# A change to a kernel

A Trainium2 kernel in Tile for eight cores. Each change is traced through the code before it is run; then its result is given, and at the end why.

## The inputs

From the reference program:

~~~python
kernel_name = 'mk_xattn_ffn_d2_seqx_r8_12bbb5'
~~~

The reference program's inputs, by name, type and shape, before any split over the cores:

~~~text
x: bfloat16 [4, 512, 128]
ctx_1024: bfloat16 [4, 32, 128]
L0_xattn_ln_m_g: bfloat16 [128]
L0_xattn_ln_m_b: bfloat16 [128]
L0_xattn_ln_l_g: bfloat16 [128]
L0_xattn_ln_l_b: bfloat16 [128]
L0_xattn_Wq: bfloat16 [128, 1024]
L0_xattn_Wkv: bfloat16 [128, 2048]
L0_xattn_Wout: bfloat16 [1024, 128]
L0_ffn_router_w: bfloat16 [128, 8]
L0_ffn_router_b: bfloat16 [8]
L0_ffn_w1: bfloat16 [8, 128, 1024]
L0_ffn_w2: bfloat16 [8, 512, 128]
L1_xattn_w_q: bfloat16 [128, 128]
L1_xattn_w_kv: bfloat16 [128, 16]
L1_xattn_w_concat: bfloat16 [128, 128]
L1_ffn_Wr: bfloat16 [128, 8]
L1_ffn_Wg: bfloat16 [8, 128, 256]
L1_ffn_Wu: bfloat16 [8, 128, 256]
L1_ffn_Wd: bfloat16 [8, 256, 128]
~~~

## The kernel

This version passes the check below.

~~~python
import concourse.bass as bass
import concourse.tile as tile
from concourse import mybir
F32 = mybir.dt.float32
F16 = mybir.dt.float16
BF16 = mybir.dt.bfloat16
ALU = mybir.AluOpType
ACTF = mybir.ActivationFunctionType
AX = mybir.AxisListType
PSUM = bass.MemoryType.PSUM
EPS = 1e-5
H = 16
def input_shard_spec():
    return {
        "x": (("core_a", "core_b"), None, None),
        "ctx_1024": (("core_a", "core_b"), None, None),
    }
def bc(ap, axis, shape):
    return ap.unsqueeze(axis).to_broadcast(shape)
def kernel(tc, ins, outs):
    nc = tc.nc
    V, S, G, T = nc.vector, nc.scalar, nc.gpsimd, nc.tensor
    x, ctx = ins["x"], ins["ctx_1024"]
    out = outs[0]
    with tc.tile_pool(name="w", bufs=1) as wp, \
         tc.tile_pool(name="act", bufs=1) as ap_, \
         tc.tile_pool(name="wk", bufs=2) as wk, \
         tc.tile_pool(name="ps", bufs=1, space=PSUM) as ps_:
        def pst(tag, dt=F32, n=None):
            n = n or (1024 if tag == "s" else 512)
            return ps_.tile([128, n], dt, name="ps_" + tag, tag=tag, bufs={"s": 2, "m": 2, "f": 1, "y": 1}[tag])
        xb = ap_.tile([128, 4, 128], BF16, name="xb")
        nc.sync.dma_start(out=xb[:].rearrange("p (h j) d -> p h j d", h=2),
                          in_=x[0].rearrange("(h p j) d -> p h j d", h=2, j=2))
        gbr = [wp.tile([2, 128], BF16, name="gbr%d" % i) for i in range(2)]
        gbn = ["ln_l_g", "ln_l_b", "ln_m_g", "ln_m_b"]
        wq = wp.tile([128, 1024], BF16, name="wq")
        wkv = wp.tile([128, 2048], BF16, name="wkv")
        cb = ap_.tile([32, 128], BF16, name="cb")
        def ld_gb(eng, i):
            eng.dma_start(out=gbr[i // 2][i % 2:i % 2 + 1, :], in_=ins["L0_xattn_" + gbn[i]][:].unsqueeze(0))
        ld_gb(nc.scalar, 0)
        ld_gb(nc.scalar, 1)
        nc.scalar.dma_start(out=wkv[:, 0:1024], in_=ins["L0_xattn_Wkv"][:, 0:1024])
        nc.sync.dma_start(out=wq[:], in_=ins["L0_xattn_Wq"][:, :])
        ld_gb(nc.sync, 2)
        ld_gb(nc.sync, 3)
        nc.sync.dma_start(out=cb[:], in_=ctx[0])
        nc.sync.dma_start(out=wkv[:, 1024:2048], in_=ins["L0_xattn_Wkv"][:, 1024:2048])
        wo = wp.tile([128, 8, 128], BF16, name="wo")
        nc.sync.dma_start(out=wo[:], in_=ins["L0_xattn_Wout"].rearrange("(c p) d -> p c d", p=128))
        par = nc.sync.partition_id() % 2
        xob = ap_.tile([128, 2, 128], BF16, name="xob")
        nc.sync.dma_start(out=xob[:], in_=x[0, bass.ds(par * 256, 256), :].rearrange("(p j) d -> p j d", j=2))
        l1kv = wp.tile([128, 16], BF16, name="l1kv")
        nc.sync.dma_start(out=l1kv[:], in_=ins["L1_xattn_w_kv"][:, :])
        l1q = wp.tile([128, 128], BF16, name="l1q")
        nc.sync.dma_start(out=l1q[:], in_=ins["L1_xattn_w_q"][:, :])
        l1o = wp.tile([128, 128], BF16, name="l1o")
        nc.sync.dma_start(out=l1o[:], in_=ins["L1_xattn_w_concat"][:, :])
        rw0 = wp.tile([128, 8], BF16, name="rw0")
        nc.sync.dma_start(out=rw0[:], in_=ins["L0_ffn_router_w"][:, :])
        rb0 = wp.tile([128, 8], BF16, name="rb0")
        nc.sync.dma_start(out=rb0[:], in_=ins["L0_ffn_router_b"][:].partition_broadcast(128))
        w1 = wp.tile([128, 8, 2, 128, 4], BF16, name="w1")
        for e in range(0, 8, 2):
            nc.sync.dma_start(out=w1[:, e:e + 2].rearrange("p e t q c -> p e (t q c)"),
                              in_=ins["L0_ffn_w1"][e:e + 2].rearrange("e p f -> p e f"))
        w2 = wp.tile([128, 8, 4, 128], BF16, name="w2")
        for e in range(0, 8, 4):
            nc.sync.dma_start(out=w2[:, e:e + 4].rearrange("p e c d -> p e (c d)"),
                              in_=ins["L0_ffn_w2"][e:e + 4].rearrange("e (p c) d -> p e (c d)", c=4))
        rwf = wp.tile([128, 2, 8], F32, name="rwf")
        rw1 = wp.tile([128, 8], BF16, name="rw1")
        nc.sync.dma_start(out=rw1[:], in_=ins["L1_ffn_Wr"][:, :])
        wg = wp.tile([128, 8, 128, 2], BF16, name="wg")
        nc.sync.dma_start(out=wg[:].rearrange("p e q c -> p e (q c)"), in_=ins["L1_ffn_Wg"].rearrange("e p f -> p e f"))
        wu = wp.tile([128, 8, 128, 2], BF16, name="wu")
        nc.sync.dma_start(out=wu[:].rearrange("p e q c -> p e (q c)"), in_=ins["L1_ffn_Wu"].rearrange("e p f -> p e f"))
        wd = wp.tile([128, 8, 2, 128], BF16, name="wd")
        nc.sync.dma_start(out=wd[:].rearrange("p e c d -> p e (c d)"),
                          in_=ins["L1_ffn_Wd"].rearrange("e (p c) d -> p e (c d)", c=2))
        warm = wp.tile([128, 512], F16, name="warm")
        V.memset(warm[:], 0.0)
        act0 = wp.tile([128, 1], F32, name="act0")
        S.activation(out=act0[:], in_=warm[:, 0:1], func=ACTF.Exp)
        idf = wp.tile([128, 128], F32, name="idf")
        G.memset(idf[:], 0.0)
        mhalf = wp.tile([128, 4], F32, name="mhalf")
        G.memset(mhalf[:], -0.5)
        G.affine_select(out=idf[:], in_=idf[:], compare_op=ALU.not_equal, fill=1.0, base=0,
                        pattern=[[-1, 128]], channel_multiplier=1)
        pwm = pst("f")
        def dummy(k, n=512):
            for i in range(k):
                T.matmul(pwm[:, 0:n], lhsT=warm[:, 0:128], rhs=warm[:, 0:n], start=True, stop=True)
        idb = wp.tile([128, 128], BF16, name="idb")
        qT = ap_.tile([128, 8, 256], F16, name="qT")
        kc = ap_.tile([128, 8, 4, 32], F16, name="kc")
        vx = ap_.tile([128, 4, 16, 65], F16, name="vx")
        vc = ap_.tile([128, 2, 2, 4, 65], F16, name="vc")
        def ln_stats(src, P, n, eps, name, mul=None):
            st = wk.tile([P, n, 6], F32, name="st" + name)
            mv = wk.tile([P, n, 2], F32, name="mv" + name)
            for i in range(n):
                V.bn_stats(st[:, i, :], src[:, i, :])
            for i in range(n):
                V.bn_aggr(mv[:, i, :], st[:, i, :])
            rs = wk.tile([P, n], F32, name="rs" + name)
            ve = wk.tile([P, n], F32, name="ve" + name)
            if mul is None:
                V.tensor_scalar(ve[:], mv[:, :, 1], eps, None, op0=ALU.add)
            else:
                V.tensor_scalar(ve[:], mv[:, :, 1], eps, mul, op0=ALU.add, op1=ALU.mult)
            G.tensor_tensor(out=rs[:], in0=ve[:], in1=mhalf[0:P, 0:n], op=ALU.pow)
            return mv, rs
        def ln_apply(dst, src, mv, rs, i):
            V.tensor_scalar(dst, src, mv[:, i, 0:1], rs[:, i:i + 1], op0=ALU.subtract, op1=ALU.mult)
        gbf = wp.tile([128, 4], F32, name="gbf")
        latT = ap_.tile([128, 512], F16, name="latT")
        def gb_cols(i):
            pgb = pst("m")
            T.matmul(pgb[:, 0:2], lhsT=gbr[i][:], rhs=idb[0:2, 0:2], start=True, stop=True)
            V.tensor_copy(gbf[:, 2 * i:2 * i + 2], pgb[:, 0:2])
        def latents():
            stx = []
            dummy(8)
            for h in range(2):
                stx.append(ln_stats(xb[:, 2 * h:2 * h + 2], 128, 2, EPS * EPS / (1.0 + EPS), "x%d" % h, 1.0 + EPS))
            V.tensor_copy(idb[:], idf[:])
            gb_cols(0)
            dummy(2)
            for h in range(2):
                pt = pst("s")
                for j in range(2):
                    zt = wk.tile([128, 128], F32, name="zt", bufs=4)
                    ln_apply(zt[:], xb[:, 2 * h + j, :], stx[h][0], stx[h][1], j)
                    T.transpose(pt[:, j * 128:(j + 1) * 128], zt[:], idf[:])
                dummy(1 + h)
                S.activation(out=latT[:, h * 256:(h + 1) * 256], in_=pt[:, 0:256], func=ACTF.Identity, scale=gbf[:, 0:1], bias=gbf[:, 1:2])
        parT = nc.tensor.partition_id() % 2
        kT = ap_.tile([128, 8, 512], F16, name="kT")
        qrhs = latT[:, bass.ds(parT * 256, 256)]
        vcp, scp = V.tensor_copy, S.copy
        ytag = [0]
        early = [True]
        def yf():
            ytag[0] += 1
            return pst(("fymm" if early[0] else "fy")[ytag[0] % (4 if early[0] else 2)])
        def q_proj(pp, ev):
            pq = yf()
            pqv = pq[:, 0:512].rearrange("p (i q) -> p i q", i=2)
            for i in range(2):
                p = 2 * pp + i
                T.matmul(pqv[:, i, :], lhsT=wq[:, p * 128:(p + 1) * 128], rhs=qrhs, start=True, stop=True)
            ev(qT[:, 2 * pp:2 * pp + 2, :], pqv)
        def k_proj(p, ev):
            pk = yf()
            T.matmul(pk[:], lhsT=wkv[:, p * 128:(p + 1) * 128], rhs=latT[:], start=True, stop=True)
            ev(kT[:, p, :], pk[:])
        def v_proj(i, hf, ev):
            pv = yf()
            T.matmul(pv[:], lhsT=latT[:, i * 128:(i + 1) * 128],
                     rhs=wkv[:, 1024 + hf * 512:1024 + (hf + 1) * 512], start=True, stop=True)
            ev(vx[:, i, 8 * hf:8 * hf + 8, 0:64], pv[:].rearrange("p (h d) -> p h d", d=64))
        idh = wp.tile([128, 128], F16, name="idh")
        msk = wp.tile([128, 4], F32, name="msk")
        ctxT = ap_.tile([128, 4, 32], F16, name="ctxT")
        def ctx_ln():
            V.tensor_copy(idh[:], idf[:])
            V.reduce_sum(out=msk[:], in_=idf[:].rearrange("p (r j) -> p r j", j=32), axis=AX.X)
            mvc, rsc = ln_stats(cb[:].unsqueeze(1), 32, 1, EPS, "c")
            zc = wk.tile([32, 128], F32, name="zc")
            return zc, mvc, rsc
        cl = []
        def ctx_z():
            zc, mvc, rsc = cl
            ln_apply(zc[:], cb[:], mvc, rsc, 0)
            gb_cols(1)
        def ctx_T():
            ptc = pst("m")
            T.transpose(ptc[:, 0:32], cl[0][:], idf[0:32, 0:32])
            V.tensor_scalar(ctxT[:], bc(ptc[:, 0:32], 1, [128, 4, 32]), gbf[:, 2:3], gbf[:, 3:4], op0=ALU.mult, op1=ALU.add)
        def ctx_k():
            pkc = pst("m")
            pkcv = pkc[:, 0:256].rearrange("p (c k) -> p c k", c=8)
            for p in range(8):
                T.matmul(pkcv[:, p, :], lhsT=wkv[:, p * 128:(p + 1) * 128], rhs=ctxT[:, 0, :], start=True, stop=True)
            for sl in range(4):
                V.tensor_copy(kc[:, sl:8:4, sl, :], pkcv[:, sl:8:4, :])
        def ctx_v(hf):
            if hf == 0:
                G.tensor_copy(vc[:, :, :, :, 64].rearrange("p a b r -> p (a b) r"), bc(msk[:], 1, [128, 4, 4]))
            pvc = pst("m")
            T.matmul(pvc[:], lhsT=ctxT[:].rearrange("p r k -> p (r k)"),
                     rhs=wkv[:, 1024 + hf * 512:1024 + (hf + 1) * 512], start=True, stop=True)
            pvcv = pvc[:].rearrange("p (s b d) -> p s b d", s=4, b=2)
            for b in range(2):
                V.tensor_tensor(out=vc[:, hf, b, :, 0:64], in0=pvcv[:, :, b, :], in1=bc(msk[:], 2, [128, 4, 64]), op=ALU.mult)
        mine = ap_.tile([128, 2, 128], BF16, name="mine")
        every = ap_.tile([128, 8, 256], BF16, name="every")
        rall = ap_.tile([128, 2, 16], F32, name="rall")
        rall1 = ap_.tile([128, 2, 16], F32, name="rall1")
        on = [ap_.tile([128, 16, 64], F16, name="on%d" % t) for t in range(2)]
        oT = [ap_.tile([128, 8, 128], F16, name="oT%d" % t) for t in range(2)]
        def scores(t, g, i, pt_):
            q0 = t * 128
            p = 2 * g + i
            ps = pst("s")
            psv = ps[:].rearrange("p (h k q) -> p h k q", h=2, k=4)
            for kt in range(4):
                for h in range(2):
                    r = slice(64 * h, 64 * h + 64)
                    T.matmul(psv[:, h, kt, :], lhsT=kT[r, p, kt * 128:(kt + 1) * 128], rhs=qT[r, p, q0:q0 + 128], start=True, stop=True)
            S.activation(out=pt_[:, 2 * i:2 * i + 2], in_=psv, func=ACTF.Exp, scale=0.125)
        def scores_c(t, gg):
            q0 = t * 128
            px = pst("s")[:].rearrange("p (h c q) -> p h c q", h=2, q=128)[:, :, 0, :]
            for i in range(4):
                p = 4 * gg + i
                for h in range(2):
                    r = slice(64 * h, 64 * h + 64)
                    T.matmul(px[:, h], lhsT=kc[r, p].rearrange("p s k -> p (s k)"), rhs=qT[r, p, q0:q0 + 128], start=(i == 0), stop=(i == 3))
            ptc_ = wk.tile([128, 2, 128], F16, name="ptc_", bufs=4)
            S.activation(out=ptc_[:], in_=px, func=ACTF.Exp, scale=0.125)
            return ptc_
        def pv(t, g, pt_, ptc_):
            po = pst("m")
            for i in range(4):
                for kt in range(4):
                    T.matmul(po[:, i * 65:(i + 1) * 65], lhsT=pt_[:, i, kt, :], rhs=vx[:, kt, 4 * g + i, :],
                             start=(kt == 0 and i == 0), stop=False, skip_group_check=True)
            for b in range(2):
                T.matmul(po[:, 0:260].rearrange("p (i b d) -> p i b d", i=2, b=2)[:, :, b, :], lhsT=ptc_[:, b, :],
                         rhs=vc[:, g // 2, b, 2 * (g % 2):2 * (g % 2) + 2, :], start=False, stop=(b == 1), skip_group_check=True)
            pov = po[:, 0:260].rearrange("p (i d) -> p i d", d=65)
            rc = rall[:, t, 4 * g:4 * g + 4]
            V.reciprocal(rc, pov[:, :, 64])
            V.tensor_tensor(out=on[t][:, 4 * g:4 * g + 4, :], in0=pov[:, :, 0:64], in1=bc(rc, 2, [128, 4, 64]), op=ALU.mult)
        def o_tr(t, g):
            pT = pst("m", F16, 1024)
            for i in range(2):
                T.transpose(pT[:, i * 128:(i + 1) * 128], on[t][:, 4 * g + 2 * i:4 * g + 2 * i + 2, :].rearrange("p h d -> p (h d)"), idh[:])
            V.tensor_copy(oT[t][:, 2 * g:2 * g + 2, :], pT[:, 0:256].rearrange("p (i q) -> p i q", i=2))
        def w_out(t):
            pacc = pst("m")
            for c in range(8):
                T.matmul(pacc[:, 0:128], lhsT=oT[t][:, c, :], rhs=wo[:, c, :], start=(c == 0), stop=(c == 7))
            x1 = wk.tile([128, 128], F32, name="x1")
            V.tensor_tensor(out=x1[:], in0=pacc[:, 0:128], in1=xob[:, t, :], op=ALU.add)
            return x1
        m1 = ap_.tile([128, 512], F16, name="m1")
        vw = ap_.tile([128, 4, 9], F16, name="vw")
        blk = ap_.tile([128, 16, 32], F16, name="blk")
        hmask = wp.tile([128, 16], F32, name="hmask")
        rctxT = ap_.tile([128, 4, 32], BF16, name="rctxT")
        def l1_ctx():
            V.reduce_sum(out=hmask[:], in_=idf[:].rearrange("p (h j) -> p h j", j=8), axis=AX.X)
            ptc2 = pst("m", BF16, 1024)
            T.transpose(ptc2[:, 0:32], cb[:], idb[0:32, 0:32])
            V.tensor_copy(rctxT[:], bc(ptc2[:, 0:32], 1, [128, 4, 32]))
        def l1_kv():
            G.tensor_copy(rwf[:, 0, :], rw0[:])
            pl = pst("m")
            kvr = ap_.tile([128, 16, 8], BF16, name="kvr")
            G.tensor_copy(kvr[:], bc(l1kv[:, 0:8], 1, [128, 16, 8]))
            T.matmul(pl[:, 0:32], lhsT=kvr[:].rearrange("p h j -> p (h j)"), rhs=rctxT[:, 0, :], start=True, stop=True)
            T.matmul(pl[:, 32:40], lhsT=rctxT[:].rearrange("p r k -> p (r k)"), rhs=l1kv[:, 8:16], start=True, stop=True)
            kv1 = ap_.tile([128, 40], F16, name="kv1")
            V.tensor_copy(kv1[:], pl[:, 0:40])
            G.tensor_copy(vw[:, :, 8], msk[:])
            G.tensor_tensor(out=vw[:, :, 0:8], in0=bc(kv1[:, 32:40], 1, [128, 4, 8]), in1=bc(msk[:], 2, [128, 4, 8]), op=ALU.mult)
            G.tensor_tensor(out=blk[:], in0=bc(kv1[:, 0:32], 1, [128, 16, 32]), in1=bc(hmask[:], 2, [128, 16, 32]), op=ALU.mult)
            pw = pst("m", BF16, 1024)
            T.transpose(pw[:, 0:128], l1q[:], idb[:])
            V.tensor_copy(l1qT[:], pw[:, 0:128])
        l1qT = ap_.tile([128, 128], BF16, name="l1qT")
        def l1_m1():
            G.tensor_copy(rwf[:, 1, :], rw1[:])
            pm = pst("f")
            T.matmul(pm[:], lhsT=l1qT[:], rhs=blk[:].rearrange("p h k -> p (h k)"), start=True, stop=True)
            V.tensor_copy(m1[:], pm[:])
        SM = ("f", "m")
        YT = ("y", "m")
        def norm_z(src):
            mv, rs = ln_stats(src[:].unsqueeze(1), 128, 1, EPS, "n")
            z = wk.tile([128, 128], F32, name="z")
            ln_apply(z[:], src[:], mv, rs, 0)
            return z
        def norm_T(z, pt):
            pz = pst(pt)
            T.transpose(pz[:, 0:128], z[:], idf[:])
            zf = wk.tile([128, 128], F32, name="zf")
            S.copy(zf[:], pz[:, 0:128])
            zT = wk.tile([128, 128], F16, name="zT")
            S.copy(zT[:], pz[:, 0:128])
            return zT, zf
        def router(zf, i, pt):
            pr = pst(pt)
            T.matmul(pr[:, 0:8], lhsT=zf[:], rhs=rwf[:, i, :], start=True, stop=True)
            return pr
        def expert_bcast(w, zT, xe, pbs):
            wb = wk.tile([128, 4, 128], F16, name="wb")
            for hf in range(2):
                pbv = pbs[hf]().rearrange("p (e q) -> p e q", e=4)
                for e in range(4):
                    T.matmul(pbv[:, e], lhsT=w[:, 4 * hf + e:4 * hf + e + 1].to_broadcast([128, 128]), rhs=idh[:], start=True, stop=True)
                if hf == 0:
                    V.tensor_tensor(out=xe[:, 0:4, :], in0=pbv, in1=bc(zT[:], 1, [128, 4, 128]), op=ALU.mult)
                else:
                    S.copy(wb[:], pbv)
                    V.tensor_tensor(out=xe[:, 4:8, :], in0=wb[:], in1=bc(zT[:], 1, [128, 4, 128]), op=ALU.mult)
        def ffn0(t, res):
            x1 = res["x1"]
            pt, yt = SM[t], YT[t]
            z = norm_z(x1)
            yield
            zT, zf = norm_T(z, pt)
            yield
            pr = router(zf, 0, pt)
            lg = wk.tile([128, 8], F32, name="lg")
            V.tensor_tensor(out=lg[:], in0=pr[:, 0:8], in1=rb0[:], op=ALU.add)
            m8 = wk.tile([128, 8], F32, name="m8")
            V.max(out=m8[:], in_=lg[:])
            oh = wk.tile([128, 8], F16, name="oh")
            V.tensor_scalar(oh[:], lg[:], m8[:, 0:1], None, op0=ALU.is_equal)
            yield
            xe = wk.tile([128, 8, 128], F16, name="xe")
            if t == 0:
                pbs = [lambda: pst("y")[:], lambda: pst("f")[:]]
            else:
                pb = pst("s")
                pbs = [lambda: pb[:, 0:512], lambda: pb[:, 512:1024]]
            expert_bcast(oh, zT, xe, pbs)
            yield
            nm = wk.tile([128, 1], F32, name="nm")
            G.tensor_scalar(nm[:], m8[:, 0:1], -1.0, 1.0, op0=ALU.mult, op1=ALU.mult)
            pe = wk.tile([128, 8], F32, name="pe")
            se = wk.tile([128, 1], F32, name="se")
            S.activation(out=pe[:], in_=lg[:], func=ACTF.Exp, bias=nm[:], accum_out=se[:])
            mp = wk.tile([128, 1], F32, name="mp")
            V.reciprocal(mp[:], se[:])
            mph = wk.tile([128, 1], F32, name="mph")
            G.tensor_scalar(mph[:], mp[:], 0.5, 1.0, op0=ALU.mult, op1=ALU.mult)
            ohf = wk.tile([128, 8], F32, name="ohf")
            G.tensor_copy(ohf[:], oh[:])
            hT = wk.tile([128, 4, 128], F16, name="hT")
            if t == 1:
                pas = pst("s")
            for c0, n in ((0, 2), (2, 1), (3, 1)):
                if t == 0:
                    pa = pst("f")[:]
                else:
                    pa = pas[:, 0:512] if c0 == 0 else pas[:, 512:1024]
                    if c0 == 3:
                        pa = pst("m")[:]
                w = n * 128
                for hf in range(2):
                    for c in range(n):
                        o = hf * w + c * 128
                        for e in range(8):
                            T.matmul(pa[:, o:o + 128], lhsT=w1[:, e, hf, :, c0 + c], rhs=xe[:, e, :], start=(e == 0), stop=(e == 7))
                th = wk.tile([128, 256], F32, name="th")
                S.activation(out=th[:, 0:w], in_=pa[:, 0:w], func=ACTF.Tanh, scale=0.5)
                sa = wk.tile([128, 256], F32, name="sa")
                V.scalar_tensor_tensor(out=sa[:, 0:w], in0=th[:, 0:w], scalar=1.0, in1=pa[:, 0:w], op0=ALU.add, op1=ALU.mult)
                V.tensor_tensor(out=hT[:, c0:c0 + n, :].rearrange("p c q -> p (c q)"), in0=sa[:, 0:w], in1=pa[:, w:2 * w], op=ALU.mult)
                if t == 1:
                    if c0 == 0:
                        pys_ = pst("s")
                        py = [pys_[:, 0:512], pys_[:, 512:1024]]
                    for c in range(c0, c0 + n):
                        for hf in range(2):
                            T.matmul(py[hf], lhsT=hT[:, c, :], rhs=w2[:, 4 * hf:4 * hf + 4, c, :], start=(c == 0), stop=(c == 3))
                yield
            ym = wk.tile([128, 8, 128], F16, name="ym")
            for hf in range(2):
                if t == 0:
                    pyh = pst("y")[:]
                    for c in range(4):
                        T.matmul(pyh, lhsT=hT[:, c, :], rhs=w2[:, 4 * hf:4 * hf + 4, c, :], start=(c == 0), stop=(c == 3))
                else:
                    pyh = py[hf]
                if hf == 0:
                    V.tensor_tensor(out=ym[:, 0:4, :], in0=pyh.rearrange("p (e d) -> p e d", e=4), in1=bc(ohf[:, 0:4], 2, [128, 4, 128]), op=ALU.mult)
                else:
                    for e in range(4):
                        S.activation(out=ym[:, 4 + e, :], in_=pyh[:, e * 128:(e + 1) * 128], func=ACTF.Copy, scale=ohf[:, 4 + e:5 + e])
            pys = pst(pt)
            for e in range(8):
                T.matmul(pys[:, 0:128], lhsT=idh[:], rhs=ym[:, e, :], start=(e == 0), stop=(e == 7))
            x2 = wk.tile([128, 128], F32, name="x2")
            V.scalar_tensor_tensor(out=x2[:], in0=pys[:, 0:128], scalar=mph[:], in1=x1[:], op0=ALU.mult, op1=ALU.add)
            res["x2"] = x2
            yield
        def xattn1(t, res):
            x2 = res["x2"]
            pt, yt = SM[t], YT[t]
            mv, rs = ln_stats(x2[:].unsqueeze(1), 128, 1, EPS, "n")
            xc = wk.tile([128, 128], F32, name="z")
            V.tensor_scalar(xc[:], x2[:], mv[:, 0, 0:1], None, op0=ALU.subtract)
            rsc_ = wk.tile([128, 1], F32, name="rsc_")
            G.tensor_scalar(rsc_[:], rs[:], 8.0 ** -0.5, 1.0, op0=ALU.mult, op1=ALU.mult)
            pz = pst(pt)
            T.transpose(pz[:, 0:128], xc[:], idf[:])
            zT = wk.tile([128, 128], F16, name="zT")
            S.copy(zT[:], pz[:, 0:128])
            yield
            ps = pst(pt)
            T.matmul(ps[:], lhsT=zT[:], rhs=m1[:], start=True, stop=True)
            pe = wk.tile([128, 512], BF16, name="pe1")
            pnT = wk.tile([128, 4, 128], BF16, name="pnT")
            pT = pst(yt, BF16, 1024)
            for q in range(2):
                S.activation(out=pe[:, 256 * q:256 * q + 256], in_=ps[:, 256 * q:256 * q + 256], func=ACTF.Exp, scale=rsc_[:])
                for i in range(2 * q, 2 * q + 2):
                    T.transpose(pT[:, i * 128:(i + 1) * 128], pe[:, 128 * i:128 * i + 128], idb[:])
                V.tensor_copy(pnT[:, 2 * q:2 * q + 2], pT[:, 256 * q:256 * q + 256].rearrange("p (i q) -> p i q", i=2))
            yield
            po = pst(yt)
            for i in range(4):
                T.matmul(po[:, 36 * i:36 * i + 36], lhsT=pnT[:, i, :], rhs=vw[:].rearrange("p r d -> p (r d)"), start=True, stop=True)
            pov = po[:, 0:144].rearrange("p (h d) -> p h d", d=9)
            V.reciprocal(rall1[:, t, :], pov[:, :, 8])
            o1 = wk.tile([128, 16, 8], F16, name="o1")
            V.tensor_tensor(out=o1[:], in0=pov[:, :, 0:8], in1=bc(rall1[:, t, :], 2, [128, 16, 8]), op=ALU.mult)
            pT2 = pst(yt, F16, 1024)
            T.transpose(pT2[:, 0:128], o1[:].rearrange("p h d -> p (h d)"), idh[:])
            o1T = wk.tile([128, 128], F16, name="o1T")
            S.copy(o1T[:], pT2[:, 0:128])
            px = pst(yt)
            T.matmul(px[:, 0:128], lhsT=o1T[:], rhs=l1o[:], start=True, stop=True)
            x3 = wk.tile([128, 128], F32, name="x3")
            V.tensor_tensor(out=x3[:], in0=px[:, 0:128], in1=x2[:], op=ALU.add)
            res["x3"] = x3
            yield
        def ffn1(t, res):
            x3 = res["x3"]
            pt, yt = SM[t], YT[t]
            z = norm_z(x3)
            yield
            zT, zf = norm_T(z, pt)
            yield
            sg = wk.tile([128, 8, 256], F16, name="sg")
            def mm4(pa, w, rhs, e):
                for i in range(2):
                    for c in range(2):
                        o = (2 * i + c) * 128
                        T.matmul(pa[:, o:o + 128], lhsT=w[:, e + i, :, c], rhs=rhs(e + i), start=True, stop=True)
            def gate(pa, e):
                mm4(pa, wg, lambda _: zT[:], e)
                so = sg[:, e:e + 2, :].rearrange("p e q -> p (e q)")
                if t == 1:
                    S.activation(out=so, in_=pa, func=ACTF.Silu)
                else:
                    th = wk.tile([128, 512], F32, name="th1")
                    S.activation(out=th[:], in_=pa, func=ACTF.Tanh, scale=0.5)
                    V.scalar_tensor_tensor(out=so, in0=th[:], scalar=1.0, in1=pa, op0=ALU.add, op1=ALU.mult)
            def bank(i):
                if t == 0:
                    return pst("fm"[i % 2])[:]
                if i % 2 == 0:
                    sb[0] = pst("s")
                return sb[0][:, 512 * (i % 2):512 * (i % 2) + 512]
            sb = [None]
            pr = router(zf, 1, pt)
            gate(bank(0), 0)
            lg = wk.tile([128, 8], F32, name="lg")
            V.tensor_copy(lg[:], pr[:, 0:8])
            m8 = wk.tile([128, 8], F32, name="m8")
            V.max(out=m8[:], in_=lg[:])
            df = wk.tile([128, 1], F32, name="df")
            V.tensor_tensor(out=df[:], in0=m8[:, 0:1], in1=m8[:, 1:2], op=ALU.subtract)
            td = wk.tile([128, 1], F32, name="td")
            S.activation(out=td[:], in_=df[:], func=ACTF.Tanh, scale=0.5)
            cs = 0.5 if t == 1 else 0.25
            wab = wk.tile([128, 2], F32, name="wab")
            G.tensor_scalar(wab[:, 0:1], td[:], cs, cs, op0=ALU.mult, op1=ALU.add)
            G.tensor_scalar(wab[:, 1:2], td[:], -cs, cs, op0=ALU.mult, op1=ALU.add)
            e2 = wk.tile([128, 8], F32, name="e2")
            V.tensor_scalar(e2[:], lg[:], m8[:, 1:2], wab[:, 1:2], op0=ALU.is_equal, op1=ALU.mult)
            e1 = wk.tile([128, 8], F32, name="e1")
            V.tensor_scalar(e1[:], lg[:], m8[:, 0:1], wab[:, 0:1], op0=ALU.is_equal, op1=ALU.mult)
            we = wk.tile([128, 8], F16, name="we1")
            G.tensor_tensor(out=we[:], in0=e1[:], in1=e2[:], op=ALU.add)
            xe = wk.tile([128, 8, 128], F16, name="xe")
            for i in range(1, 4):
                gate(bank(i), 2 * i)
            yield
            expert_bcast(we, zT, xe, [lambda: pst(pt)[:], lambda: pst(YT[t])[:]])
            yield
            po = pst(YT[t])
            for i in range(4):
                pu = bank(i)
                mm4(pu, wu, lambda e: xe[:, e, :], 2 * i)
                hh = wk.tile([128, 4, 128], F16, name="hh1", bufs=3)
                V.tensor_tensor(out=hh[:].rearrange("p c q -> p (c q)"), in0=sg[:, 2 * i:2 * i + 2, :].rearrange("p e q -> p (e q)"), in1=pu, op=ALU.mult)
                for j in range(4):
                    e, c = 2 * i + j // 2, j % 2
                    T.matmul(po[:, 0:128], lhsT=hh[:, j, :], rhs=wd[:, e, c, :], start=(e == 0 and c == 0), stop=(e == 7 and c == 1))
                yield
            V.tensor_tensor(out=mine[:, t, :], in0=po[:, 0:128], in1=x3[:], op=ALU.add)
            yield
        def run(gen, n=99):
            for _ in range(n):
                if next(gen, 1) is not None:
                    return
        R = [{}, {}]
        seq = [(t, g) for t in range(2) for g in range(4)]
        P, C = {}, {}
        def pvn(n):
            t, g = seq[n]
            pv(t, g, P[n], C[t, g // 2])
        def otr(n):
            o_tr(*seq[n])
        def sc(t, gg):
            C[t, gg] = scores_c(t, gg)
        def wout(t):
            R[t]["x1"] = w_out(t)
        L = lambda f, *a: (lambda: f(*a))
        def late():
            early[0] = False
        def late():
            early[0] = False
        ch = []
        def chain(t):
            yield from ffn0(t, R[t])
            yield from xattn1(t, R[t])
            yield from ffn1(t, R[t])
        def go(n=1):
            if not ch:
                ch.append(chain(0))
            for _ in range(n):
                next(ch[0], None)
        fills = {
            (0, 0): [L(k_proj, 2, vcp), L(k_proj, 3, scp)],
            (0, 1): [L(ctx_z), L(v_proj, 0, 0, vcp), L(v_proj, 1, 0, scp)],
            (1, 0): [L(v_proj, 2, 0, vcp), L(v_proj, 3, 0, scp), L(q_proj, 2, vcp)],
            (1, 1): [L(ctx_T), L(k_proj, 4, vcp), L(k_proj, 5, scp)],
            (2, 0): [L(ctx_k), L(q_proj, 3, vcp)],
            (2, 1): [L(k_proj, 6, vcp), L(k_proj, 7, scp), L(late), L(ctx_v, 0)],
            (3, 0): [L(v_proj, 0, 1, vcp), L(sc, 0, 0)],
            (3, 1): [L(v_proj, 1, 1, scp), L(pvn, 0), L(v_proj, 2, 1, vcp)],
            (4, 0): [L(pvn, 1), L(otr, 0), L(v_proj, 3, 1, scp), L(sc, 0, 1)],
            (4, 1): [L(ctx_v, 1), L(otr, 1), L(pvn, 2)],
            (5, 0): [L(pvn, 3), L(otr, 2)],
            (5, 1): [L(l1_kv), L(otr, 3), L(wout, 0)],
            (6, 0): [L(go), L(sc, 1, 0)],
            (6, 1): [L(pvn, 4), L(go)],
            (7, 0): [L(pvn, 5), L(otr, 4), L(go), L(sc, 1, 1)],
            (7, 1): [L(otr, 5), L(go)],
        }
        EN = mybir.EngineType
        with tc.manual_schedule(engines={EN.PE, EN.Activation, EN.DVE, EN.Pool}):
            latents()
            cl.extend(ctx_ln())
            l1_ctx()
            G.memset(kc[:], 0.0)
            G.memset(vx[:, :, :, 64:65], 1.0)
            q_proj(0, vcp)
            k_proj(0, scp)
            k_proj(1, scp)
            q_proj(1, vcp)
            for n, (t, g) in enumerate(seq):
                P[n] = wk.tile([128, 4, 4, 128], F16, name="pt_", bufs=8)
                for i in range(2):
                    scores(t, g, i, P[n])
                    for f in fills[n, i]:
                        f()
            pvn(6)
            go()
            otr(6)
            pvn(7)
            go()
            l1_m1()
            otr(7)
            wout(1)
        ch = ch[0]
        c0, c1 = ch, chain(1)
        done = [False, False]
        for _ in range(40):
            for c in (c1, c0):
                next(c, None)
        with tc.collective(replica_groups=[list(range(8))], shared_outs=[every[:]], sems=1) as cc:
            (recv,) = cc.sems
            cc.remote_dma_broadcast_einops(every[:], mine[:].rearrange("p j d -> p (j d)"), remote_sem=recv, repeat="R p f -> S p R f")
            cc.wait_inc(recv, 16, acquire=[every[:]])
        ov = out.rearrange("b s d -> (b s) d").rearrange("(r p j) d -> p r (j d)", r=8, j=2)
        nc.sync.dma_start(out=ov, in_=every[:])
~~~

## The check

Each version is built for the chip and then run in the instruction-level simulator with its race detector on. The run must end, and the outputs must be finite and agree with the reference within bounds. A version can fail by a data race, a semaphore race, a deadlock, NaN or inf, wrong values, a read of memory that it has not written, or a refusal by the build. The simulator fills memory that was never written with NaN and refuses most reads of bytes that still belong to an earlier tile. Tile gives a tile its slot at its first write; tiles of one tag take their slots in the order in which the code first writes them, while other ready work may be reordered; a deadlock over slots is found when the kernel is built.

## Change 1, to the kernel above

~~~diff
--- before.py
+++ after.py
@@ -26,9 +26,11 @@
          tc.tile_pool(name="act", bufs=1) as ap_, \
          tc.tile_pool(name="wk", bufs=2) as wk, \
          tc.tile_pool(name="ps", bufs=1, space=PSUM) as ps_:
+        pools = {}
+        BUFS = {"m": 2, "f": 1, "y": 1, "s": 2, "a": 3, "w": 1}
         def pst(tag, dt=F32, n=None):
             n = n or (1024 if tag == "s" else 512)
-            return ps_.tile([128, n], dt, name="ps_" + tag, tag=tag, bufs={"s": 2, "m": 2, "f": 1, "y": 1}[tag])
+            return pools.get(tag, ps_).tile([128, n], dt, name="ps_" + tag, tag=tag, bufs=BUFS[tag])
         xb = ap_.tile([128, 4, 128], BF16, name="xb")
         nc.sync.dma_start(out=xb[:].rearrange("p (h j) d -> p h j d", h=2),
                           in_=x[0].rearrange("(h p j) d -> p h j d", h=2, j=2))
@@ -276,12 +278,12 @@
             V.tensor_copy(l1qT[:], pw[:, 0:128])
         l1qT = ap_.tile([128, 128], BF16, name="l1qT")
         def l1_m1():
-            G.tensor_copy(rwf[:, 1, :], rw1[:])
             pm = pst("f")
             T.matmul(pm[:], lhsT=l1qT[:], rhs=blk[:].rearrange("p h k -> p (h k)"), start=True, stop=True)
             V.tensor_copy(m1[:], pm[:])
         SM = ("f", "m")
         YT = ("y", "m")
+        AT = ("f", "a")
         def norm_z(src):
             mv, rs = ln_stats(src[:].unsqueeze(1), 128, 1, EPS, "n")
             z = wk.tile([128, 128], F32, name="z")
@@ -299,20 +301,9 @@
             pr = pst(pt)
             T.matmul(pr[:, 0:8], lhsT=zf[:], rhs=rwf[:, i, :], start=True, stop=True)
             return pr
-        def expert_bcast(w, zT, xe, pbs):
-            wb = wk.tile([128, 4, 128], F16, name="wb")
-            for hf in range(2):
-                pbv = pbs[hf]().rearrange("p (e q) -> p e q", e=4)
-                for e in range(4):
-                    T.matmul(pbv[:, e], lhsT=w[:, 4 * hf + e:4 * hf + e + 1].to_broadcast([128, 128]), rhs=idh[:], start=True, stop=True)
-                if hf == 0:
-                    V.tensor_tensor(out=xe[:, 0:4, :], in0=pbv, in1=bc(zT[:], 1, [128, 4, 128]), op=ALU.mult)
-                else:
-                    S.copy(wb[:], pbv)
-                    V.tensor_tensor(out=xe[:, 4:8, :], in0=wb[:], in1=bc(zT[:], 1, [128, 4, 128]), op=ALU.mult)
         def ffn0(t, res):
             x1 = res["x1"]
-            pt, yt = SM[t], YT[t]
+            pt, yt, at = SM[t], YT[t], AT[t]
             z = norm_z(x1)
             yield
             zT, zf = norm_T(z, pt)
@@ -326,13 +317,16 @@
             V.tensor_scalar(oh[:], lg[:], m8[:, 0:1], None, op0=ALU.is_equal)
             yield
             xe = wk.tile([128, 8, 128], F16, name="xe")
-            if t == 0:
-                pbs = [lambda: pst("y")[:], lambda: pst("f")[:]]
-            else:
-                pb = pst("s")
-                pbs = [lambda: pb[:, 0:512], lambda: pb[:, 512:1024]]
-            expert_bcast(oh, zT, xe, pbs)
-            yield
+            wb = wk.tile([128, 4, 128], F16, name="wb")
+            for hf in range(2):
+                pbv = pst((at, yt)[hf] if t == 0 else at)[:].rearrange("p (e q) -> p e q", e=4)
+                for e in range(4):
+                    T.matmul(pbv[:, e], lhsT=oh[:, 4 * hf + e:4 * hf + e + 1].to_broadcast([128, 128]), rhs=idh[:], start=True, stop=True)
+                if hf == 0:
+                    V.tensor_tensor(out=xe[:, 0:4, :], in0=pbv, in1=bc(zT[:], 1, [128, 4, 128]), op=ALU.mult)
+                else:
+                    S.copy(wb[:], pbv)
+                    V.tensor_tensor(out=xe[:, 4:8, :], in0=wb[:], in1=bc(zT[:], 1, [128, 4, 128]), op=ALU.mult)
             nm = wk.tile([128, 1], F32, name="nm")
             G.tensor_scalar(nm[:], m8[:, 0:1], -1.0, 1.0, op0=ALU.mult, op1=ALU.mult)
             pe = wk.tile([128, 8], F32, name="pe")
@@ -345,54 +339,50 @@
             ohf = wk.tile([128, 8], F32, name="ohf")
             G.tensor_copy(ohf[:], oh[:])
             hT = wk.tile([128, 4, 128], F16, name="hT")
-            if t == 1:
-                pas = pst("s")
+            yield
             for c0, n in ((0, 2), (2, 1), (3, 1)):
-                if t == 0:
-                    pa = pst("f")[:]
-                else:
-                    pa = pas[:, 0:512] if c0 == 0 else pas[:, 512:1024]
-                    if c0 == 3:
-                        pa = pst("m")[:]
+                pa = pst(at)[:]
                 w = n * 128
-                for hf in range(2):
-                    for c in range(n):
+                for c in range(n):
+                    for hf in range(2):
                         o = hf * w + c * 128
                         for e in range(8):
                             T.matmul(pa[:, o:o + 128], lhsT=w1[:, e, hf, :, c0 + c], rhs=xe[:, e, :], start=(e == 0), stop=(e == 7))
+                    if n == 2 and c == 0:
+                        yield
                 th = wk.tile([128, 256], F32, name="th")
                 S.activation(out=th[:, 0:w], in_=pa[:, 0:w], func=ACTF.Tanh, scale=0.5)
                 sa = wk.tile([128, 256], F32, name="sa")
                 V.scalar_tensor_tensor(out=sa[:, 0:w], in0=th[:, 0:w], scalar=1.0, in1=pa[:, 0:w], op0=ALU.add, op1=ALU.mult)
                 V.tensor_tensor(out=hT[:, c0:c0 + n, :].rearrange("p c q -> p (c q)"), in0=sa[:, 0:w], in1=pa[:, w:2 * w], op=ALU.mult)
-                if t == 1:
-                    if c0 == 0:
-                        pys_ = pst("s")
-                        py = [pys_[:, 0:512], pys_[:, 512:1024]]
-                    for c in range(c0, c0 + n):
-                        for hf in range(2):
-                            T.matmul(py[hf], lhsT=hT[:, c, :], rhs=w2[:, 4 * hf:4 * hf + 4, c, :], start=(c == 0), stop=(c == 3))
                 yield
             ym = wk.tile([128, 8, 128], F16, name="ym")
-            for hf in range(2):
+            py = [None, None]
+            for s in range(2):
                 if t == 0:
-                    pyh = pst("y")[:]
-                    for c in range(4):
-                        T.matmul(pyh, lhsT=hT[:, c, :], rhs=w2[:, 4 * hf:4 * hf + 4, c, :], start=(c == 0), stop=(c == 3))
+                    todo = [(s, c) for c in range(4)]
+                    py[s] = pst(yt)
                 else:
-                    pyh = py[hf]
-                if hf == 0:
-                    V.tensor_tensor(out=ym[:, 0:4, :], in0=pyh.rearrange("p (e d) -> p e d", e=4), in1=bc(ohf[:, 0:4], 2, [128, 4, 128]), op=ALU.mult)
-                else:
+                    todo = [(hf, c) for c in (2 * s, 2 * s + 1) for hf in range(2)]
+                    if s == 0:
+                        py = [pst(yt), pst(yt)]
+                for hf, c in todo:
+                    T.matmul(py[hf][:], lhsT=hT[:, c, :], rhs=w2[:, 4 * hf:4 * hf + 4, c, :], start=(c == 0), stop=(c == 3))
+                if t == 0 and s == 0 or t == 1 and s == 1:
+                    V.tensor_tensor(out=ym[:, 0:4, :], in0=py[0][:].rearrange("p (e d) -> p e d", e=4), in1=bc(ohf[:, 0:4], 2, [128, 4, 128]), op=ALU.mult)
+                if s == 1:
                     for e in range(4):
-                        S.activation(out=ym[:, 4 + e, :], in_=pyh[:, e * 128:(e + 1) * 128], func=ACTF.Copy, scale=ohf[:, 4 + e:5 + e])
-            pys = pst(pt)
+                        if e == 0:
+                            V.tensor_scalar(ym[:, 4 + e, :], py[1][:, e * 128:(e + 1) * 128], ohf[:, 4 + e:5 + e], None, op0=ALU.mult)
+                        else:
+                            S.activation(out=ym[:, 4 + e, :], in_=py[1][:, e * 128:(e + 1) * 128], func=ACTF.Copy, scale=ohf[:, 4 + e:5 + e])
+                yield
+            pys = pst(at)
             for e in range(8):
                 T.matmul(pys[:, 0:128], lhsT=idh[:], rhs=ym[:, e, :], start=(e == 0), stop=(e == 7))
             x2 = wk.tile([128, 128], F32, name="x2")
             V.scalar_tensor_tensor(out=x2[:], in0=pys[:, 0:128], scalar=mph[:], in1=x1[:], op0=ALU.mult, op1=ALU.add)
             res["x2"] = x2
-            yield
         def xattn1(t, res):
             x2 = res["x2"]
             pt, yt = SM[t], YT[t]
@@ -401,6 +391,7 @@
             V.tensor_scalar(xc[:], x2[:], mv[:, 0, 0:1], None, op0=ALU.subtract)
             rsc_ = wk.tile([128, 1], F32, name="rsc_")
             G.tensor_scalar(rsc_[:], rs[:], 8.0 ** -0.5, 1.0, op0=ALU.mult, op1=ALU.mult)
+            yield
             pz = pst(pt)
             T.transpose(pz[:, 0:128], xc[:], idf[:])
             zT = wk.tile([128, 128], F16, name="zT")
@@ -409,13 +400,18 @@
             ps = pst(pt)
             T.matmul(ps[:], lhsT=zT[:], rhs=m1[:], start=True, stop=True)
             pe = wk.tile([128, 512], BF16, name="pe1")
+            for q in range(2):
+                S.activation(out=pe[:, 256 * q:256 * q + 256], in_=ps[:, 256 * q:256 * q + 256], func=ACTF.Exp, scale=rsc_[:])
+            if t == 1:
+                pre = wk.tile([128, 1], F32, name="pre")
+                S.activation(out=pre[:], in_=pe[:, 0:1], func=ACTF.Silu)
+            yield
             pnT = wk.tile([128, 4, 128], BF16, name="pnT")
             pT = pst(yt, BF16, 1024)
             for q in range(2):
-                S.activation(out=pe[:, 256 * q:256 * q + 256], in_=ps[:, 256 * q:256 * q + 256], func=ACTF.Exp, scale=rsc_[:])
                 for i in range(2 * q, 2 * q + 2):
                     T.transpose(pT[:, i * 128:(i + 1) * 128], pe[:, 128 * i:128 * i + 128], idb[:])
-                V.tensor_copy(pnT[:, 2 * q:2 * q + 2], pT[:, 256 * q:256 * q + 256].rearrange("p (i q) -> p i q", i=2))
+                (S.copy if q and t else V.tensor_copy)(pnT[:, 2 * q:2 * q + 2], pT[:, 256 * q:256 * q + 256].rearrange("p (i q) -> p i q", i=2))
             yield
             po = pst(yt)
             for i in range(4):
@@ -424,16 +420,17 @@
             V.reciprocal(rall1[:, t, :], pov[:, :, 8])
             o1 = wk.tile([128, 16, 8], F16, name="o1")
             V.tensor_tensor(out=o1[:], in0=pov[:, :, 0:8], in1=bc(rall1[:, t, :], 2, [128, 16, 8]), op=ALU.mult)
+            yield
             pT2 = pst(yt, F16, 1024)
             T.transpose(pT2[:, 0:128], o1[:].rearrange("p h d -> p (h d)"), idh[:])
             o1T = wk.tile([128, 128], F16, name="o1T")
             S.copy(o1T[:], pT2[:, 0:128])
+            yield
             px = pst(yt)
             T.matmul(px[:, 0:128], lhsT=o1T[:], rhs=l1o[:], start=True, stop=True)
             x3 = wk.tile([128, 128], F32, name="x3")
             V.tensor_tensor(out=x3[:], in0=px[:, 0:128], in1=x2[:], op=ALU.add)
             res["x3"] = x3
-            yield
         def ffn1(t, res):
             x3 = res["x3"]
             pt, yt = SM[t], YT[t]
@@ -441,30 +438,27 @@
             yield
             zT, zf = norm_T(z, pt)
             yield
-            sg = wk.tile([128, 8, 256], F16, name="sg")
-            def mm4(pa, w, rhs, e):
-                for i in range(2):
-                    for c in range(2):
-                        o = (2 * i + c) * 128
-                        T.matmul(pa[:, o:o + 128], lhsT=w[:, e + i, :, c], rhs=rhs(e + i), start=True, stop=True)
-            def gate(pa, e):
-                mm4(pa, wg, lambda _: zT[:], e)
-                so = sg[:, e:e + 2, :].rearrange("p e q -> p (e q)")
+            hs = []
+            def gate_up(e):
+                pp = [pst("a"), pst("a")]
+                for pa, w in zip(pp, (wg, wu)):
+                    for i in range(2):
+                        for c in range(2):
+                            o = (2 * i + c) * 128
+                            T.matmul(pa[:, o:o + 128], lhsT=w[:, e + i, :, c], rhs=zT[:], start=True, stop=True)
+                sg = wk.tile([128, 512], F16, name="sg")
                 if t == 1:
-                    S.activation(out=so, in_=pa, func=ACTF.Silu)
+                    S.activation(out=sg[:], in_=pp[0][:], func=ACTF.Silu)
                 else:
                     th = wk.tile([128, 512], F32, name="th1")
-                    S.activation(out=th[:], in_=pa, func=ACTF.Tanh, scale=0.5)
-                    V.scalar_tensor_tensor(out=so, in0=th[:], scalar=1.0, in1=pa, op0=ALU.add, op1=ALU.mult)
-            def bank(i):
-                if t == 0:
-                    return pst("fm"[i % 2])[:]
-                if i % 2 == 0:
-                    sb[0] = pst("s")
-                return sb[0][:, 512 * (i % 2):512 * (i % 2) + 512]
-            sb = [None]
+                    S.activation(out=th[:], in_=pp[0][:], func=ACTF.Tanh, scale=0.5)
+                    V.scalar_tensor_tensor(out=sg[:], in0=th[:], scalar=1.0, in1=pp[0][:], op0=ALU.add, op1=ALU.mult)
+                hh = wk.tile([128, 4, 128], F16, name="hh1", bufs=4)
+                V.tensor_tensor(out=hh[:].rearrange("p c q -> p (c q)"), in0=sg[:], in1=pp[1][:], op=ALU.mult)
+                hs.append(hh)
+            gate_up(0)
+            yield
             pr = router(zf, 1, pt)
-            gate(bank(0), 0)
             lg = wk.tile([128, 8], F32, name="lg")
             V.tensor_copy(lg[:], pr[:, 0:8])
             m8 = wk.tile([128, 8], F32, name="m8")
@@ -481,25 +475,45 @@
             V.tensor_scalar(e2[:], lg[:], m8[:, 1:2], wab[:, 1:2], op0=ALU.is_equal, op1=ALU.mult)
             e1 = wk.tile([128, 8], F32, name="e1")
             V.tensor_scalar(e1[:], lg[:], m8[:, 0:1], wab[:, 0:1], op0=ALU.is_equal, op1=ALU.mult)
-            we = wk.tile([128, 8], F16, name="we1")
+            we = wk.tile([128, 8], F32, name="we1")
             G.tensor_tensor(out=we[:], in0=e1[:], in1=e2[:], op=ALU.add)
-            xe = wk.tile([128, 8, 128], F16, name="xe")
-            for i in range(1, 4):
-                gate(bank(i), 2 * i)
-            yield
-            expert_bcast(we, zT, xe, [lambda: pst(pt)[:], lambda: pst(YT[t])[:]])
-            yield
-            po = pst(YT[t])
-            for i in range(4):
-                pu = bank(i)
-                mm4(pu, wu, lambda e: xe[:, e, :], 2 * i)
-                hh = wk.tile([128, 4, 128], F16, name="hh1", bufs=3)
-                V.tensor_tensor(out=hh[:].rearrange("p c q -> p (c q)"), in0=sg[:, 2 * i:2 * i + 2, :].rearrange("p e q -> p (e q)"), in1=pu, op=ALU.mult)
+            yield
+            acc = x3
+            ym = wk.tile([128, 4, 128], F16, name="ym1")
+            pys = pst(("f", "y")[t])
+            py = [None, None]
+            def down(i):
+                nonlocal acc
+                if t == 0 or i % 2 == 0:
+                    py[i // 2] = pst(yt)
                 for j in range(4):
                     e, c = 2 * i + j // 2, j % 2
-                    T.matmul(po[:, 0:128], lhsT=hh[:, j, :], rhs=wd[:, e, c, :], start=(e == 0 and c == 0), stop=(e == 7 and c == 1))
-                yield
-            V.tensor_tensor(out=mine[:, t, :], in0=po[:, 0:128], in1=x3[:], op=ALU.add)
+                    o = (e % (2 if t == 0 else 4)) * 128
+                    T.matmul(py[i // 2][:, o:o + 128], lhsT=hs[i][:, j, :], rhs=wd[:, e, c, :], start=(c == 0), stop=(c == 1))
+                o = (2 * i % (2 if t == 0 else 4)) * 128
+                nacc = wk.tile([128, 128], F32, name="acc%d" % (i % 2))
+                V.scalar_tensor_tensor(out=nacc[:], in0=py[i // 2][:, o:o + 128], scalar=we[:, 2 * i:2 * i + 1], in1=acc[:], op0=ALU.mult, op1=ALU.add)
+                acc = nacc
+                S.activation(out=ym[:, i, :], in_=py[i // 2][:, o + 128:o + 256], func=ACTF.Copy, scale=we[:, 2 * i + 1:2 * i + 2])
+            def fold(i):
+                T.matmul(pys[:, 0:128], lhsT=idh[:], rhs=ym[:, i, :], start=(i == 0), stop=(i == 3))
+            gate_up(2)
+            yield
+            down(0)
+            gate_up(4)
+            yield
+            down(1)
+            fold(0)
+            gate_up(6)
+            yield
+            down(2)
+            fold(1)
+            yield
+            down(3)
+            fold(2)
+            yield
+            fold(3)
+            V.tensor_tensor(out=mine[:, t, :], in0=pys[:, 0:128], in1=acc[:], op=ALU.add)
             yield
         def run(gen, n=99):
             for _ in range(n):
@@ -532,55 +546,67 @@
                 ch.append(chain(0))
             for _ in range(n):
                 next(ch[0], None)
+        def chain1():
+            ch.append(chain(1))
+            next(ch[1], None)
+        def merge(order):
+            for c in order.split():
+                if c[0] == "d":
+                    dummy(int(c[1:]), 128)
+                else:
+                    next(ch[int(c)], None)
         fills = {
             (0, 0): [L(k_proj, 2, vcp), L(k_proj, 3, scp)],
             (0, 1): [L(ctx_z), L(v_proj, 0, 0, vcp), L(v_proj, 1, 0, scp)],
             (1, 0): [L(v_proj, 2, 0, vcp), L(v_proj, 3, 0, scp), L(q_proj, 2, vcp)],
-            (1, 1): [L(ctx_T), L(k_proj, 4, vcp), L(k_proj, 5, scp)],
-            (2, 0): [L(ctx_k), L(q_proj, 3, vcp)],
+            (1, 1): [L(k_proj, 4, vcp), L(k_proj, 5, vcp), L(ctx_T)],
+            (2, 0): [L(q_proj, 3, vcp), L(ctx_k), L(l1_kv)],
             (2, 1): [L(k_proj, 6, vcp), L(k_proj, 7, scp), L(late), L(ctx_v, 0)],
             (3, 0): [L(v_proj, 0, 1, vcp), L(sc, 0, 0)],
-            (3, 1): [L(v_proj, 1, 1, scp), L(pvn, 0), L(v_proj, 2, 1, vcp)],
-            (4, 0): [L(pvn, 1), L(otr, 0), L(v_proj, 3, 1, scp), L(sc, 0, 1)],
-            (4, 1): [L(ctx_v, 1), L(otr, 1), L(pvn, 2)],
-            (5, 0): [L(pvn, 3), L(otr, 2)],
-            (5, 1): [L(l1_kv), L(otr, 3), L(wout, 0)],
-            (6, 0): [L(go), L(sc, 1, 0)],
-            (6, 1): [L(pvn, 4), L(go)],
+            (3, 1): [L(v_proj, 1, 1, vcp), L(pvn, 0), L(v_proj, 2, 1, vcp)],
+            (4, 0): [L(pvn, 1), L(v_proj, 3, 1, scp), L(sc, 0, 1)],
+            (4, 1): [L(otr, 0), L(ctx_v, 1), L(pvn, 2)],
+            (5, 0): [L(otr, 1), L(pvn, 3)],
+            (5, 1): [L(otr, 2), L(l1_m1)],
+            (6, 0): [L(otr, 3), L(sc, 1, 0)],
+            (6, 1): [L(wout, 0), L(go), L(pvn, 4)],
             (7, 0): [L(pvn, 5), L(otr, 4), L(go), L(sc, 1, 1)],
             (7, 1): [L(otr, 5), L(go)],
         }
         EN = mybir.EngineType
-        with tc.manual_schedule(engines={EN.PE, EN.Activation, EN.DVE, EN.Pool}):
-            latents()
-            cl.extend(ctx_ln())
-            l1_ctx()
-            G.memset(kc[:], 0.0)
-            G.memset(vx[:, :, :, 64:65], 1.0)
-            q_proj(0, vcp)
-            k_proj(0, scp)
-            k_proj(1, scp)
-            q_proj(1, vcp)
-            for n, (t, g) in enumerate(seq):
-                P[n] = wk.tile([128, 4, 4, 128], F16, name="pt_", bufs=8)
-                for i in range(2):
-                    scores(t, g, i, P[n])
-                    for f in fills[n, i]:
-                        f()
-            pvn(6)
-            go()
-            otr(6)
-            pvn(7)
-            go()
-            l1_m1()
-            otr(7)
-            wout(1)
-        ch = ch[0]
-        c0, c1 = ch, chain(1)
-        done = [False, False]
-        for _ in range(40):
-            for c in (c1, c0):
-                next(c, None)
+        with tc.tile_pool(name="psA", bufs=1, space=PSUM) as psa:
+            pools["s"] = psa
+            with tc.manual_schedule(engines={EN.PE, EN.Activation, EN.DVE, EN.Pool}):
+                latents()
+                cl.extend(ctx_ln())
+                l1_ctx()
+                G.memset(kc[:], 0.0)
+                G.memset(vx[:, :, :, 64:65], 1.0)
+                q_proj(0, vcp)
+                k_proj(0, scp)
+                k_proj(1, scp)
+                q_proj(1, vcp)
+                for n, (t, g) in enumerate(seq):
+                    P[n] = wk.tile([128, 4, 4, 128], F16, name="pt_", bufs=8)
+                    for i in range(2):
+                        scores(t, g, i, P[n])
+                        for f in fills[n, i]:
+                            f()
+        with tc.tile_pool(name="psB", bufs=1, space=PSUM) as psb:
+            pools["a"] = pools["w"] = psb
+            pwm = pst("w")
+            with tc.manual_schedule(engines={EN.PE}):
+                G.tensor_copy(rwf[:, 1, :], rw1[:])
+                pvn(6)
+                go()
+                otr(6)
+                pvn(7)
+                go()
+                otr(7)
+                go()
+                wout(1)
+                chain1()
+                merge("0 1 0 1 0 1 0 d6 1 0 1 0 1 0 1 0 1 0 1 0 d4 1 d4 0 1 0 0 1 0 1 0 1 0 1 0 d2 0 1 0 d4 1 d4 1 d4 1 1 1 1 1 1 1 1 1 1 0 0 0 0")
         with tc.collective(replica_groups=[list(range(8))], shared_outs=[every[:]], sems=1) as cc:
             (recv,) = cc.sems
             cc.remote_dma_broadcast_einops(every[:], mine[:].rearrange("p j d -> p (j d)"), remote_sem=recv, repeat="R p f -> S p R f")
~~~

### Trace

**1. Hunks in order.**
- `pst` looks up `pools.get(tag, ps_)`, and `BUFS` adds "a" (3) and "w" (1).
- `l1_m1` loses the `rwf[:, 1, :]` copy. `AT = ("f", "a")` is new.
- `expert_bcast` goes. `ffn0` inlines it, with more yields, one `at` bank per `pa`, and `py` in `yt`.
- `xattn1` gains yields, a `pre` Silu and an `S.copy`.
- `ffn1` becomes `gate_up`/`down`/`fold` on tags "a", `yt` and `pys`; the routing weight now applies after Wd.
- `fills` is reordered; `l1_kv` and `l1_m1` come earlier.
- Pool `psA` holds "s", then `psB` holds "a" and "w". Only PE is manual in the second block, which `merge` drives.

**2. PSUM space.** `ps_` holds m 2 + f 1 + y 1 = 4 banks. `psA` holds two "s" tiles of 1024 fp32, 2 × 4 KiB = 4 banks. `psB` holds 3 + 1 = 4. Either way the total is 8, the count the Trainium skill gives per partition. Is "s" used after `psA` closes? Its users are `latents`, `scores` and `scores_c`; the last `sc(1,1)` is in fill (7, 0), inside `psA`. The old ffn uses of "s" are removed. Tile orders the reuse of those banks by its releases.

**3. `pwm`.** `pwm = pst("w")` rebinds the same local of `kernel` that `dummy` closes over. Calls in `latents` hit "f"; calls in `merge` hit "w". No dummy tile holds "f" afterwards.

**4. Fills: producers before readers.**
- `scores` at n=2 needs p=4,5: `k_proj` 4 and 5 in (1,1), `q_proj` 2 in (1,0).
- n=3 needs p=6,7: (2,1) and (2,0).
- `ctx_T` (1,1) precedes `ctx_k` (2,0), which precedes `sc(0,0)` (3,0).
- `pvn(2)` needs `v_proj(3,1)` (4,0), `ctx_v(1)` earlier in (4,1), and `sc(0,1)` (4,0).
- `otr(0..3)` run at (4,1), (5,0), (5,1), (6,0); `wout(0)` and then the first `go` at (6,1).
- `l1_kv` at (2,0) reads `msk`, `hmask`, `rctxT`, `idb`, all written by `ctx_ln`, `l1_ctx` or `latents`. `l1_m1` at (5,1) reads `blk` and `l1qT` from it.
- `rwf[:, 1, :]` is now written at the head of the `psB` block, before any `router(zf, 1, pt)`.

All reads have earlier writers.

**5. Segments.** Each chain has 26:
- F1 norm, F2 transpose, F3 router, F4 broadcast;
- F5/F6 first `pa` in halves, F7, F8, F9/F10 `py`;
- F11 `x2` and stats, F12–F16 xattn, F17 `x3` and norm, F18 transpose;
- F19 `gate_up(0)`, F20 router, F21 `gate_up(2)`, F22–F25 `down(0..3)`, F26 `mine`.

Fills run chain 0's F1–F3, and three more `go` calls run F4–F6. `chain1` runs chain 1's F1.

**6. `merge` by hand.** It begins 0:7, 1:2, 0:8, 1:3, 0:9, 1:4, 0:10, 1:5. Six pairs after d6 reach 1:10, 0:16. Then 1:11, 0:17, 1:12, 0:18, 0:19, 1:13, 0:20, 1:14, 0:21, 1:15, 0:22, 1:16, 0:23, 0:24, 1:17, 0:25, 1:18, 1:19. Ten ones follow: 1:20–1:26 plus three empty. Four zeros run 0:26 plus three empty. Both `mine` halves are written.

**7. Does tag "y" (one slot) deadlock?** Chain 1's `pys = pst("y")` is first written by `fold(0)` in 1:23 and held to 1:26. A chain 0 `py` on "y" placed between would wait on a later PE instruction. Chain 0's last "y" is `down(3)` in 0:25, before 1:18. No overlap.

**8. Tag "f".** Chain 0's `pys` is written from 0:23 and held to the end. Its last earlier "f" is the router tile in 0:20, copied to `lg` there. Chain 1 uses no "f". Before that each "f" tile (such as `pbv`, `pa`, `pys`, `pz`, `ps`) is consumed before the next is written; `pa` spans only F5–F6.

**9. Tags "m" and "a".** Chain 1 holds both "m" slots over 1:9–1:10; the merge puts 0:15 between, which uses "y". In 1:24 the second `py` takes an "m" slot while the first is already read. For "a", chain 1's last `ffn0` tile is `pys` in 1:11, before chain 0's first `gate_up` in 0:19. `gate_up` takes two of three slots; the following one waits only for ACT and DVE reads of the previous pair, whose matmuls are earlier on PE. Chain 1's first `gate_up` (1:19) follows chain 0's last (0:23).

**10. SBUF rings of two.**
- `hh1` has 4 slots: chain 0's four tiles are read by 0:25, before 1:19.
- From F12 on, `zT` order is 0:12, 1:12, 0:18, 1:18; 0:18 needs only 0:12's, finished in 0:13.
- `acc1`: chain 0's i=3 tile lives until 0:26, after chain 1's `down(3)` wants a slot. The other slot, from chain 1's i=1, is freed by its i=2 add, so one is free.
- `we1`, `ym1`, `x2`, `x3`, `ohf`, `mph` have one live tile per chain.

SBUF shrinks: two `sg` tiles fall from 4 KiB to 1 KiB each, outweighing one more `hh1` (1 KiB), `acc` (2 KiB) and `ym1` (2 KiB) by about 1 KiB.

**11. Accumulation bits.** The Trainium skill says a starting matmul clears the bits of its whole bank on the written quadrants, leaving data. In `pa`, groups of eight run one after another. In `py` of t=1 the two open groups sit in separate tiles, so separate banks. In `down`, each (c=0, c=1) pair closes before the next start, and t=1's i=1 start clears only bits of finished columns 0–255. `pys` stays alone in its bank. No partial sum is lost.

**12. Arithmetic.** `gate_up` gives unweighted silu·up (doubled for t=0, where `cs` = 0.25 compensates). `down` reads offset o for expert 2i into `acc` and o+128 for 2i+1 into `ym`; for i=1, t=1, o = 256, matching e%4 = 2. `fold` sums four odd experts; `acc` starts from `x3`. Weighting after the linear Wd equals weighting the `wu` input. Range of fp16 `hh` grows only by the removed weight.

**13. Legality.** GpSimd touches no PSUM: `we` adds SBUF tiles. Each `scalar_tensor_tensor` has one PSUM tensor. Scalars and ACT scales are fp32 [128,1]. `pre` reads `pe` after its Exp. `nonlocal acc` binds after `acc = x3`.

**14. Weighing.** No fault emerges. The riskiest access is chain 1's long-held "y" `pys`; the merge order placing 0:25 before 1:23 closes it. Residual risk lies in pool handover and builder scheduling with only PE fixed. The forecast is a pass.

Verdict before the run: it passes the check (chance of passing: 85 in 100).

### Result

The version passed the check.

## Why change 1 passed

A near version deadlocked:

~~~text
concourse.bass_interp.DeadlockException: Deadlock detected!
Tile ps_w_1255 (needed by I-1256, InstMatmult from kernel.py::302) is waiting for a slot of tag 'w' of pool 'psB' (bufs=1); all of that tag's slots are held by ps_w_780.
If the tiles on a line above must be live at the same time, raise bufs= for their tag or give some of them another tag.
Core 0, ins I-1258, InstTensorCopy from kernel.py::463 deadlocked waiting for instruction I-1256, InstMatmult from kernel.py::302 to complete in instruction I-1258
Core 0, ins I-1260, InstMax from kernel.py::465 deadlocked waiting for instruction I-1258, InstTensorCopy from kernel.py::463 to complete in instruction I-1260
[cut]
~~~

From that version to this one:

~~~diff
--- before.py
+++ after.py
@@ -459,5 +459,5 @@
             gate_up(0)
             yield
-            pr = router(zf, 1, "w")
+            pr = router(zf, 1, pt)
             lg = wk.tile([128, 8], F32, name="lg")
             V.tensor_copy(lg[:], pr[:, 0:8])
@@ -481,5 +481,5 @@
             acc = x3
             ym = wk.tile([128, 4, 128], F16, name="ym1")
-            pys = pst(pt)
+            pys = pst(("f", "y")[t])
             py = [None, None]
             def down(i):
~~~

The near version breaks on a tag with one slot whose holder is still needed by later PE work. `BUFS` gives `"w": 1`, and `pwm = pst("w")` takes that slot at the first `dummy` matmul of `merge` (`d6`).

The order string places `d6 d4 d4` before chain 0's router segment (0:20) and `d2 d4 d4 d4` after it. `pwm` therefore stays live across that router, and PE follows the written order inside `manual_schedule(engines={EN.PE})`.

The kept line is `pr = router(zf, 1, pt)`. With `SM = ("f", "m")`, chain 0's `pr` goes to "f" and chain 1's to "m". Their earlier tiles are read by ACT or DVE without needing a later PE instruction. `V.tensor_copy(lg[:], pr[:, 0:8])` then frees `pr`. The other differing line moves chain 1's `pys` from "m" to "y"; the printed part of the message names no tile of either tag.

The near version wrote `router(zf, 1, "w")`. Its message says a "w" tile needed by a matmul waits for the slot held by `ps_w_780`, which is `pwm`, the only "w" tile written before chain 0's router. Counting from the hunk at line 459, the stalled InstTensorCopy (463) and InstMax (465) are the `lg` copy and `V.max`. The holder could be released only after dummies that stand behind the stalled matmul on PE, so the cycle closes.

The slot rule is in the message and in the check's statement; the PE order comes from the code.

The trace in hindsight. The forecast was right. Recounting gives the same 26 segments per chain and the same `merge` order. Steps 5, 6 and 8 carry most of the pass: the 0:20 router tile on "f" is copied to `lg` before the next "f" tenant of 0:23.

One gap remains: step 3 notes that `merge` dummies hit "w" but does not ask whether another tile could want that slot while `pwm` lives. That is the risk the near run exposes, so the trace closes it only indirectly, through the tags it lists.

The result settles step 14's residual doubt on pool handover and builder scheduling for this version in the simulator. The chip was not run.

To carry over. When a one-slot PSUM tag holds a scratch tile that later matmuls still write, check that no other tile of that tag is first written between those matmuls on an engine kept in written order.
